# A change to a kernel

A Trainium2 kernel in raw Bass. Each change is traced through the code before it is run; then its result is given, and at the end why.

## The inputs

From the reference program:

~~~python
kernel_name = 'mk_gps_d2_gnn_r64_6ef481'
~~~

The reference program's inputs, by name, type and shape:

~~~text
x: float32 [128, 512]
src: int32 [2048]
dst: int32 [2048]
edge_weight: float32 [2048]
L0_gnn_W_gcn: float32 [2, 512, 512]
L0_gnn_b_gcn: float32 [2, 512]
L0_gnn_W_mlp: float32 [2, 512, 512]
L0_gnn_b_mlp: float32 [2, 512]
L0_mix_Wq: float32 [512, 512]
L0_mix_Wkv: float32 [1024, 512]
L0_ffn_Wg: float32 [512, 8]
L0_ffn_W1: float32 [8, 512, 1024]
L0_ffn_b1: float32 [8, 1024]
L0_ffn_W2: float32 [8, 1024, 512]
L0_ffn_b2: float32 [8, 512]
L1_gnn_W: float32 [512, 512]
L1_gnn_b: float32 [512]
L1_gnn_diffusion_weights: float32 [4]
L1_mix_W_qkv: float32 [512, 1536]
L1_mix_W_out: float32 [512, 512]
L1_mix_b_out: float32 [512]
L1_ffn_gate_w: float32 [512, 16]
L1_ffn_routing_bias: float32 [16]
L1_ffn_w1: float32 [16, 512, 1365]
L1_ffn_w2: float32 [16, 512, 1365]
L1_ffn_w3: float32 [16, 1365, 512]
L1_ffn_sw1: float32 [512, 1365]
L1_ffn_sw2: float32 [512, 1365]
L1_ffn_sw3: float32 [1365, 512]
~~~

## The kernel

This version passes the check below. Parts that the changes do not touch are left out, as marked.

~~~python
import numpy as np
import concourse.bass as bass
from concourse import mybir
ALU = mybir.AluOpType
ACT = mybir.ActivationFunctionType
AX_X = mybir.AxisListType.X
F32 = mybir.dt.float32
F32R = mybir.dt.float32r
I32 = mybir.dt.int32
P = 128
D = 512
KT = D // P
# ... lines 13 to 16 left out
DH = D // HEADS
PAIRS = HEADS // 2
PW = 2 * (DH + 1)
# ... lines 20 to 22 left out
EG = P // TOP0
GROUPS = E0 // EG
CHUNKS0 = F0 // D
E1 = 16
K1 = 4
F1 = 1365
NE = E1 + 1
# ... lines 30 to 36 stand in the diff
FEW = P // 2
HALVES = P // FEW
CW = -(-F1 // (2 * HALVES)) * 2
S_OWN = CW // P
S_TAIL = CW - S_OWN * P
S_TILES = S_OWN + 1
assert S_TAIL <= FEW and HALVES * S_OWN + 1 == FT
S_CHUNK = [(0, 512), (512, CW - 512)]
S_HT = [(0, 4), (4, S_TILES - 4)]
BUSY = P * K1 // (FEW + 1)
KINDS = "D" + "SD" * BUSY + "SS"
FULL = [m for m in range(NE) if KINDS[m] == "D"]
SPARSE = [m for m in range(NE) if KINDS[m] == "S"]
assert len(KINDS) == NE and len(FULL) == 1 + BUSY and len(SPARSE) == E1 - BUSY
# ... lines 51 to 53 left out
SPREADS = [(0, 4), (4, 4), (8, E1 - BUSY - 8)]
ROUNDS = 1 + KT + len(SPREADS)
# ... lines 56 to 66 left out
HALF = [slice(0, D // 2), slice(D // 2, D)]
# ... lines 68 to 73 left out
def gps_kernel(nc, x, small_in, gcn_w, mlp_w, mlp_b, wq0, wk0, wv0, w1_0, b1_0, w2_0, b2_0,
# ... lines 75 to 82 left out
    def place(name, shape, dt, at):
        return nc.alloc_sbuf_tensor_at(name, shape, dt, offset=at)
    class Cursor:
        def __init__(self, at):
            self.at = at
        def __call__(self, name, shape, dt=F32):
            t = place(name, shape, dt, self.at)
            self.at += up32(int(np.prod(shape[1:])) * 4)
            return t
    w_set = [place(f"w_set{i}", [P, KT, EG, D], F32, slot_at(i)) for i in range(SLOTS)]
# ... lines 93 to 113 left out
    at_tail = c.at
    c = Cursor(slot_at(0))
    w1_all, w2_all = (c(f"{name}_all", [P, KT, HALVES * CW]) for name in ("w1", "w2"))
    w1_raw, w2_raw = ([t[:, k] for k in range(KT)] for t in (w1_all, w2_all))
    w3_raw = c("w3_raw", [P, FT, D])
    bout_all = c("bout_all", [P, D])
    pair_at = [c.at, c.at + size_pair, at_tail, at_tail + size_pair, slot_at(3)]
    assert c.at + 2 * size_pair <= slot_at(3) and at_tail + 2 * size_pair <= at_d
    s_hi = [place(f"s_hi{i}", [P, SLOT], F32R, at) for i, at in enumerate(pair_at)]
# ... lines 123 to 134 stand in the diff
    place_no = c("place_no", [E1, 1])
    at_place = c("at_place", [E1, E1])
    chosen = c("chosen", [P, E1])
    chosenT = c("chosenT", [E1, P])
    positionT = c("positionT", [E1, P])
    plain = c("plain", [P, E1])
    plainT = c("plainT", [E1, P])
    scaled_gate = c("scaled_gate", [P, BUSY])
    table = c("table", [P, E1], I32)
    assert c.at <= at_tail
# ... lines 145 to 158 stand in the diff
    xT_hi = d("xT_hi", [P, KT, P], F32R)
    xT_lo = d("xT_lo", [P, KT, P], F32R)
    d_rank = Cursor(at_xT)
    rank_diff = d_rank("rank_diff", [P, EG, P])
    rank_ge = d_rank("rank_ge", [P, EG, P])
    xsT = place("xsT", [P, KT, P], F32, at_xT)
# ... lines 165 to 191 left out
    rstd = d("rstd", [P, 1])
# ... lines 193 to 203 left out
    at_rank = d.at
    rank_t = [d(f"rank_t{i}", [P, E1, E1]) for i in range(2)]
    b1_rows = [place("b1_rows0", [E0, D], F32, at_x2), d("b1_rows1", [E0, D])]
    b2_rows = place("b2_rows", [E0, D], F32, at_rank)
    at_e = d.at
    h = d("h", [P, FT * P])
    act_a = d("act_a", [P, F1])
    hT_hi = d("hT_hi", [P, FT, P], F32R)
    hT_lo = d("hT_lo", [P, FT, P], F32R)
# ... lines 213 to 225 left out
    gnn_b_row = place("gnn_b_row", [1, D], F32, e.at)
# ... lines 227 to 240 left out
    assert max(d.at, e.at, f.at) <= nc.sbuf_usable_end, (d.at, e.at)
    ps = nc.alloc_psum_tensor("ps", [P, 8, 512], F32)
    def bank(i):
        return ps[:, i, :]
    def tiles(i):
        return ps[:, i, :].rearrange("p (t n) -> p t n", t=KT)
    def row_of(i):
        return ps[:, i:i + NC, :].rearrange("p b n -> p (b n)")[:, 0:F1]
    def half_tiles(i, b):
        return ps[:, i + b, HALF[0]].rearrange("p (t n) -> p t n", t=KT // 2)
    def half_bank(i):
        return ps[:, i, HALF[0]]
# ... lines 253 to 256 left out
    mix_halves = [ps[:, i, HALF[0]].rearrange("p (t n) -> p t n", t=KT // 2) for i in (0, 7)]
    mean2_ps = ps[:, 5, 0:2]
    plan = Cursor(0)
    def plan_cols(n):
        plan.at += n
        return slice(plan.at - n, plan.at)
# ... lines 263 to 266 left out
    position_at = bank(7)[:, plan_cols(E1)][:, 0:len(SPARSE)]
    gate_at = bank(7)[:, plan_cols(E1)]
    assert plan.at <= 512
    def both_halves(i):
        return ps[:, i:i + 2, HALF[0]].rearrange("p b (t n) -> p b t n", t=KT // 2)
    last_halves = [half_bank(7), half_bank(6)]
    sum_halves = [half_bank(0), half_bank(1)]
    first_gathered = bank(6)[:, 0:KT * FEW]
    rounds = [bank(i) for i in (2, 2, 2, 2, 7, 2, 7)]
# ... lines 276 to 279 left out
    def sem(name):
        return nc.alloc_semaphore(name)
# ... lines 282 to 295 left out
    xn_ready, xnT_ps, xnT_ready = sem("xn_ready"), sem("xnT_ps"), sem("xnT_ready")
# ... lines 297 to 299 left out
    q_ps, k_ps, v_ps = sem("q_ps"), sem("k_ps"), sem("v_ps")
    negq_ready, negk_ready, expq_ready, expk_ready = (sem(n) for n in ("negq_ready", "negk_ready", "expq_ready", "expk_ready"))
    qphi_ready, kphi_ready, v_ready = sem("qphi_ready"), sem("kphi_ready"), sem("v_ready")
    scale_ps, xsT_ready = sem("scale_ps"), sem("xsT_ready")
    kv_ps, kv_ready, att_ps, mix_ready = sem("kv_ps"), sem("kv_ready"), sem("att_ps"), sem("mix_ready")
    ah_ps, ah_ready, gcn_ps, gcn_ready = sem("ah_ps"), sem("ah_ready"), sem("gcn_ps"), sem("gcn_ready")
# ... lines 306 to 311 stand in the diff
    mid_ready, midT_ps, midT_ready = sem("mid_ready"), sem("midT_ps"), sem("midT_ready")
    ffn_used, unit_ps, unit_ready, ffn0_ps, x2_ready = (sem(n) for n in ("ffn_used", "unit_ps", "unit_ready", "ffn0_ps", "x2_ready"))
    mean2_ps_ready, poly_sums_ps, poly_sums_ready = sem("mean2_ps_ready"), sem("poly_sums_ps"), sem("poly_sums_ready")
    ld_gnn_b, scaled_poly_ready, zT_ps, zT_ready = sem("ld_gnn_b"), sem("scaled_poly_ready"), sem("zT_ps"), sem("zT_ready")
    x1_ready, x1_total_ready, squares_ready, gate_parts = (sem(n) for n in ("x1_ready", "x1_total_ready", "squares_ready", "gate_parts"))
    wout_sum_ready = sem("wout_sum_ready")
# ... lines 318 to 322 left out
    raw_used, hTS_ready, y_few_ready, added = (sem(n) for n in ("raw_used", "hTS_ready", "y_few_ready", "added"))
    plan_ready, plan_ps, table_ready = (sem(n) for n in ("plan_ready", "plan_ps", "table_ready"))
    rows_ready, hots_ready, gates_ready, round_ps, round_ready = (sem(n) for n in ("rows_ready", "hots_ready", "gates_ready", "round_ps", "round_ready"))
    hT_ps, hT_hi_ready, hT_lo_ready = sem("hT_ps"), sem("hT_hi_ready"), sem("hT_lo_ready")
    last_ps, sum_ps, out_ready, out_stored = sem("last_ps"), sem("sum_ps"), sem("out_ready"), sem("out_stored")
# ... lines 328 to 339 left out
    for m in range(NE + 1):
        for part, e, n in ((0, m, KT), (2, m - 1, W3_UNITS), (1, m, KT)):
            if 0 <= e < NE:
# ... lines 343 to 359 left out
    def few_no(m):
        return SPARSE.index(m)
    def own_rows(g):
        return slice(FEW * g, FEW * g + FEW)
    block = nc.Block()
    with block as blk:
        @blk.sync
        def _(sp):
# ... lines 368 to 412 left out
            for t, (to, w, landed) in enumerate(((wk1_sb, wk1, ld_k), (wq1_sb, wq1, ld_q), (wv1_sb, wv1, ld_v))):
                sp.wait_ge(ffn_used, used_of(set_no(0, 1, 1), t))
                sp.dma_start(to[:], w).then_inc(landed, 16)
# ... lines 416 to 439 left out
            sp.dma_start(bout_all[:], row(bout).to_broadcast([P, D])).then_inc(ld_l1_rows, 16)
# ... lines 441 to 447 left out
            for m in range(1, NE):
                at = FULL.index(m) - 1 if is_full(m) else BUSY + SPARSE.index(m)
                expert_now = sp.value_load(table[0:1, at:at + 1], min_val=0, max_val=E1 - 1)
# ... lines 451 to 455 left out
            next_down(NE - 1, expert_then)
            for b in range(2):
                sp.wait_ge(out_ready, b + 1)
                sp.dma_start(out[:, HALF[b]], xn[:, HALF[b]]).then_inc(out_stored, 16)
            sp.wait_ge(out_stored, 32)
        @blk.gpsimd
        def _(pool):
            pg = nc.gpsimd
            n = [0]
            def then(ins):
                n[0] += 1
                ins.then_inc(pool_seq, 1)
                pool.wait_ge(pool_seq, n[0])
# ... lines 469 to 484 left out
            def rsqrt_var(l):
                pool.wait_ge(var_ready, l + 1)
                pg.tensor_tensor(rstd[:], var_eps[:], neg_half[:], ALU.pow).then_inc(rstd_ready, 1)
# ... lines 488 to 493 left out
            def clear_pads(pairs):
                for i in pairs:
                    pg.memset(s_hi[i][:, F1:even(F1)].bitcast(F32), 0.0).then_inc(pads, 1)
                    pg.memset(s_lo[i][:, F1:even(F1)].bitcast(F32), 0.0).then_inc(pads, 1)
# ... lines 498 to 500 left out
            for k in range(KT):
                pg.tensor_copy(gate_hi[:, k], gate1_w[:, k]).then_inc(gate_parts, 1)
                pool.wait_ge(gate_parts, 2 * k + 1)
                pg.tensor_tensor(gate_lo[:, k], gate1_w[:, k], gate_hi[:, k].bitcast(F32), ALU.subtract).then_inc(gate_parts, 1)
# ... lines 505 to 509 left out
        def _(act):
# ... lines 511 to 516 left out
            def copy_xnT(l, i):
                act.wait_ge(xnT_ps, l + 1)
                a.copy(xnT[:], tiles(i)).then_inc(xnT_ready, 1)
# ... lines 520 to 525 left out
            def copy_v(l):
                act.wait_ge(v_ps, l + 1)
                v_in = bank(4).rearrange("p (h v) -> p h v", h=HEADS)
                if l == 0:
                    a.copy(v_aug[:, :, 0:DH], v_in).then_inc(v_ready, 1)
                else:
                    act.wait_ge(rstd_ready, 3)
                    a.activation(v_aug[:, :, 0:DH], v_in, ACT.Copy, scale=rstd[:]).then_inc(v_ready, 1)
            def copy_ah(i):
                act.wait_ge(ah_ps, i + 1)
                a.copy(ahT[:], tiles(1)).then_inc(ah_ready, 1)
# ... lines 537 to 541 left out
            a.copy(y[:], bank(1)).then_inc(y_ready, 1)
# ... lines 543 to 549 left out
            act.wait_ge(xn_ready, 2)
# ... lines 551 to 554 left out
            for g in range(GROUPS):
# ... lines 556 to 560 left out
                if g == 0:
                    act.wait_ge(ffn_used, used_of(set_no(g, 1, 1), KT - 1))
                    a.activation(unit_out[:], bank(2), ACT.Copy, accum_out=unit_sum[:, 0:1]).then_inc(unit_ready, 1)
            for b in range(2):
                act.wait_ge(unit_ps, b + 1)
                a.activation(unit_out[:, HALF[b]], unit_1_ps[b], ACT.Copy,
                             accum_out=unit_sum[:, 1 + b:2 + b]).then_inc(unit_ready, 1)
            for i, (_, ts) in enumerate(FIRST):
                act.wait_ge(xnT_ps, 3 + i)
                a.copy(xnT[:, ts], x_parts[i]).then_inc(xnT_ready, 1)
            act.wait_ge(var_ready, 3)
            for b in range(2):
                a.copy(x2[:, HALF[b]], x2_ps[b]).then_inc(x2_ready, 1)
            def hi_up(g, raw, landed, e):
# ... lines 575 to 577 left out
                a.copy(s_hi[pair_of(g)][:, 0:F1], raw[:, 0:F1]).then_inc(hi_ready, 1)
            def hi_w1(e, k):
                hi_up(unit_w1(e, k), w1_raw[k], ld_up[0][k // ROWS], e)
            def hi_w2(e, k):
                hi_up(unit_w2(e, k), w2_raw[k], ld_up[1][k // ROWS], e)
            def hi_w3(e, u):
# ... lines 584 to 587 left out
                a.copy(s_hi[pair_of(g)][:, 0:n * D], w3_raw[:, t0:t0 + n].rearrange("p t n -> p (t n)")).then_inc(hi_ready, 1)
            def silu(e):
# ... lines 590 to 594 left out
                a.activation(act_a[:], row_of(0), ACT.Silu, scale=rstd[:]).then_inc(act_ready, 1)
# ... lines 596 to 599 left out
            def hT_to_hi(e, c):
                act.wait_ge(hT_ps, turned(e) + c + 1)
                t0, n = HT_CHUNK[c]
                a.copy(hT_hi[:, t0:t0 + n], tiles(NC + c)[:, 0:n]).then_inc(hT_hi_ready, 1)
            def copy_hTS(e, c):
                act.wait_ge(hT_ps, turned(e) + c + 1)
                t0, n = S_HT[c]
                a.copy(hTS[:, t0:t0 + n], tiles(NC + c)[:, 0:n]).then_inc(hTS_ready, 1)
            def copy_first_gather():
                act.wait_ge(round_ps, FIRST_GATHER)
                a.copy(exS[:, :, 0:FEW], first_gathered.rearrange("p (t n) -> p t n", t=KT)).then_inc(round_ready, 1)
            def copy_gathered(k):
                act.wait_ge(round_ps, REST_GATHER + k)
                a.copy(exS[:, k, FEW:FEW * len(SPARSE)], rounds[k]).then_inc(round_ready, 1)
# ... lines 614 to 620 stand in the diff
            hi_w1(0, 1)
            act.wait_ge(zT_ps, 1)
            a.copy(zT[:], tiles(0)).then_inc(zT_ready, 1)
            exp_q(1)
            act.wait_ge(ld_wout, 16)
            for k in range(KT):
                if k > 1:
                    act.wait_ge(wout_sum_ready, k - 1)
                a.activation((xn, gnn)[k % 2][:], wout_sb[:, k, 2:2 + D], ACT.Copy, accum_out=wout_sum[:, k]).then_inc(wout_sum_ready, 1)
            for b in range(2):
                act.wait_ge(mixT_ps, 1 + b)
                a.copy(mixT[:, HALF_T[b]], mix_halves[b]).then_inc(mixT_ready, 1)
                if b == 0:
                    hi_w1(0, 2)
            act.wait_ge(x1_ready, 1)
            act.wait_ge(wout_sum_ready, KT)
            a.activation(xn[:], x1[:], ACT.Copy, accum_out=x1_total).then_inc(x1_total_ready, 1)
            hi_w1(0, 3)
            for i, (_, ts) in enumerate(FIRST):
                act.wait_ge(xnT_ps, 6 + i)
                a.copy(xT_hi[:, ts], x3_parts[i]).then_inc(x_hi_ready, 1)
            act.wait_ge(xn_ready, 7)
            act.wait_ge(x1_total_ready, 1)
            a.activation(xn[:], x3[:], ACT.Square, scale=D ** -0.5, accum_out=x3_squares).then_inc(squares_ready, 1)
            act.wait_ge(q_ps, 2)
            act.wait_ge(k_ps, 2)
            hi_w2(0, 0)
            act.wait_ge(v_ps, 2)
# ... lines 649 to 655 stand in the diff
            hi_w2(0, 3)
            silu(0)
            hi_w3(0, 0)
            copy_first_gather()
            hi_w3(0, 1)
            hi_w3(0, 2)
            hi_w3(0, 3)
            copy_gathered(0)
            for chunk in range(NC):
                hT_to_hi(0, chunk)
            copy_gathered(1)
            silu_few(1)
# ... lines 668 to 673 stand in the diff
                hi_w3(e, 1)
                hi_w3(e, 2)
                hT_to_hi(e, 0)
                hi_w3(e, 3)
                hT_to_hi(e, 1)
# ... lines 679 to 685 stand in the diff
                    hi_w2(m, 0)
                    hi_w2(m, 1)
                    silu(m)
                    hi_w2(m, 2)
                    hi_w2(m, 3)
                elif is_full(m - 1):
# ... lines 692 to 697 left out
            copy_hTS(NE - 1, 0)
            copy_hTS(NE - 1, 1)
        @blk.vector
        def _(dve):
            v = nc.vector
            n_seq = [0]
            def then(ins):
                n_seq[0] += 1
                ins.then_inc(seq, 1)
                dve.wait_ge(seq, n_seq[0])
# ... lines 708 to 711 left out
            def normalise(l, x_in):
                dve.wait_ge(rstd_ready, l + 1)
                v.tensor_scalar(xn[:], x_in, mean_var[:, 0:1], rstd[:], ALU.subtract, ALU.mult).then_inc(xn_ready, 1)
# ... lines 715 to 724 left out
            def scale_xT():
                dve.wait_ge(scale_ps, 1)
                dve.wait_ge(xnT_ready, 5)
                v.tensor_tensor(xsT[:], xnT[:], bank(2)[:, 0:P].unsqueeze(1).to_broadcast([P, KT, P]),
                                ALU.mult).then_inc(xsT_ready, 1)
            def scaled_keys():
                dve.wait_ge(k_ps, 2)
                v.tensor_scalar(neg_k[:], bank(3), rstd[:], 0.0, ALU.mult, ALU.min).then_inc(negk_ready, 1)
                then(v.tensor_scalar(k_phi[:], bank(3), rstd[:], 0.0, ALU.mult, ALU.max))
# ... lines 734 to 750 left out
            def keep_diagonal(l):
# ... lines 752 to 754 left out
                for half in range(2):
                    rows, cols = slice(DH * half, DH * half + DH), slice(PW // 2 * half, PW // 2 * half + PW // 2)
                    last = v.tensor_copy(own[rows, :, :, cols], kv[rows, :, :, cols])
                last.then_inc(kv_ready, 1)
            def attended(l):
# ... lines 760 to 764 left out
                v.tensor_tensor(mix[:].rearrange("p (b h c) -> p b h c", b=2, c=DH), o[:, :, :, 0:DH],
                                r.unsqueeze(3).to_broadcast([P, 2, HEADS // 2, DH]), ALU.mult).then_inc(mix_ready, 1)
            def attended_half(b):
# ... lines 768 to 772 left out
                v.tensor_tensor(mix[:, HALF[b]].rearrange("p (h c) -> p h c", c=DH), o[:, :, 0:DH],
                                r.unsqueeze(2).to_broadcast([P, HEADS // 2, DH]), ALU.mult).then_inc(mix_ready, 1)
# ... lines 775 to 777 left out
            def gcn_bias(layer):
                dve.wait_ge(gcn_ps, layer + 1)
                v.tensor_tensor(gcnT[:], tiles(7), gcn_bT_sb[:, layer].unsqueeze(2).to_broadcast([P, KT, P]),
                                ALU.add).then_inc(gcn_ready, 1)
            def lo_up(g, raw):
                dve.wait_ge(hi_ready, g + 1)
                pair = pair_of(g)
                v.tensor_tensor(s_lo[pair][:, 0:F1], raw[:, 0:F1], s_hi[pair][:, 0:F1].bitcast(F32), ALU.subtract).then_inc(lo_ready, 1)
            def lo_w1(e, k):
                lo_up(unit_w1(e, k), w1_raw[k])
            def lo_w2(e, k):
                lo_up(unit_w2(e, k), w2_raw[k])
            def lo_w3(e, u):
# ... lines 791 to 794 left out
                pair = pair_of(g)
                v.tensor_tensor(s_lo[pair][:, 0:n], w3_raw[:, t0:t0 + tiles_n].rearrange("p t n -> p (t n)"),
                                s_hi[pair][:, 0:n].bitcast(F32), ALU.subtract).then_inc(lo_ready, 1)
# ... lines 798 to 808 left out
            then(v.tensor_tensor(ew_lo[:], ew, ew_hi[:].bitcast(F32), ALU.subtract))
            dve.wait_ge(consts, N_CONSTS)
            cols = iota[:].unsqueeze(1).to_broadcast([P, EQ, P])
            for q in range(ET // EQ):
                def of_edge(t):
                    return t[:, EQ * q:EQ * q + EQ].bitcast(F32).unsqueeze(2).to_broadcast([P, EQ, P])
# ... lines 815 to 819 left out
                v.tensor_tensor(hot[:, :, 0], hot[:, :, 2].bitcast(F32), of_edge(ew_hi), ALU.mult)
                v.tensor_tensor(hot[:, :, 1], hot[:, :, 2].bitcast(F32), of_edge(ew_lo), ALU.mult).then_inc(hot_ready, 1)
# ... lines 822 to 829 left out
            then(v.tensor_tensor(deg[:, 2:3], deg[:, 1:2], deg[:, 3:4], ALU.mult))
            v.tensor_scalar(adj1[:], adj1[:], deg[:, 2:3], None, ALU.mult).then_inc(adj1_ready, 1)
            negative_k(0)
            dve.wait_ge(adjT_ps, 1)
            v.tensor_scalar(adjT[:], bank(5)[:, 0:P], deg[:, 2:3], None, ALU.mult)
            v.tensor_tensor(cnt[:, 1], bank(5)[:, P:2 * P], cnt[:, 0], ALU.add).then_inc(adjT_ready, 1)
            def power(k):
# ... lines 837 to 839 left out
                then(v.scalar_tensor_tensor(polyT[:], poly_a[:, k], diff_w[:, k:k + 1], polyT[:], ALU.mult, ALU.add))
# ... lines 841 to 849 left out
            v.tensor_scalar(poly_a[:, 0], cnt[:, 1], small[:, 5:6], None, ALU.mult).then_inc(poly_ready, 1)
            then(v.tensor_scalar(polyT[:], ident[:], diff_w[:, 0:1], None, ALU.mult))
# ... lines 852 to 858 left out
            v.scalar_tensor_tensor(polyT[:], poly_bank(3), diff_w[:, 3:4], polyT[:], ALU.mult, ALU.add).then_inc(poly_ready, 1)
# ... lines 860 to 868 left out
            v.tensor_scalar(small[:, 0:1], small[:, 2:3], -1.0, None, ALU.mult).then_inc(max0_ready, 1)
            dve.wait_ge(exp0_ready, 1)
            then(v.reciprocal(small[:, 3:4], small[:, 1:2]))
            v.tensor_scalar(probs0[:], probs0[:], small[:, 3:4], None, ALU.mult).then_inc(probs_ready, 1)
            dve.wait_ge(probs_bc, 1)
            def choose(g):
                every = bank(5 + g).rearrange("p (e m) -> p e m", m=P)
                own = probs0[:, EG * g:EG * g + EG]
                then(v.tensor_tensor(rank_diff[:], every, own.unsqueeze(2).to_broadcast([P, EG, P]), ALU.subtract))
                then(v.scalar_tensor_tensor(rank_ge[:], rank_diff[:], 0.0,
                                            below[:].unsqueeze(1).to_broadcast([P, EG, P]), ALU.is_ge, ALU.mult))
                then(v.scalar_tensor_tensor(rank_ge[:], rank_diff[:], 0.0, rank_ge[:], ALU.is_gt, ALU.max))
                then(v.tensor_reduce(rank0[g][:], rank_ge[:], AX_X, ALU.add))
                v.tensor_tensor(hot_tok[g][:], iota[:, 0:TOP0].unsqueeze(1).to_broadcast([P, EG, TOP0]),
                                rank0[g][:].unsqueeze(2).to_broadcast([P, EG, TOP0]), ALU.is_equal).then_inc(tok_ready, 1)
                dve.wait_ge(tok_ready, g + 1)
                v.tensor_tensor(hot_gate[g][:], hot_tok[g][:], own.unsqueeze(2).to_broadcast([P, EG, TOP0]),
                                ALU.mult).then_inc(hot_gate_ready, 1)
# ... lines 887 to 897 left out
            v.tensor_scalar(x1_sum, mean_var[:, 0:1], float(D), None, ALU.mult)
# ... lines 899 to 910 left out
            then(v.tensor_scalar(mean2, mean2_ps[:, 0:1], mean2_ps[:, 1:2], 1.0 / D, ALU.add, ALU.mult))
            for b, ts in FIRST:
# ... lines 913 to 915 left out
                v.tensor_scalar(xn[:, cols], x2_ps[b][:, own], mean2, None, ALU.subtract).then_inc(xn_ready, 1)
# ... lines 917 to 919 left out
            v.tensor_scalar(scaled_polyT, polyT[:], rstd[:], None, ALU.mult).then_inc(scaled_poly_ready, 1)
            scaled_keys()
            lo_w1(0, 0)
            lo_w1(0, 1)
# ... lines 924 to 934 left out
            lo_w1(0, 2)
            dve.wait_ge(x1_total_ready, 1)
            dve.wait_ge(wout_ps, 1)
            then(v.tensor_scalar(minus_mean3, wout_halves[0][:, 0:1], x1_total, -1.0 / D, ALU.add, ALU.mult))
            for b in range(2):
                dve.wait_ge(wout_ps, b + 1)
                v.scalar_tensor_tensor(x3[:, HALF[b]], wout_halves[b][:, 1 - b:1 - b + D // 2], minus_mean3, x1[:, HALF[b]],
                                       ALU.add, ALU.add).then_inc(xn_ready, 1)
            v.memset(h[:, F1:FT * P], 0.0)
            for i, (_, ts) in enumerate(FIRST):
                dve.wait_ge(x_hi_ready, i + 1)
                v.tensor_tensor(xT_lo[:, ts], x3_parts[i], xT_hi[:, ts].bitcast(F32), ALU.subtract).then_inc(x_lo_ready, 1)
# ... lines 947 to 949 left out
            lo_w1(0, 3)
            def gated(e):
# ... lines 952 to 956 left out
                v.scalar_tensor_tensor(h[:, 0:F1], act_a[:], gate, row_of(NC), ALU.mult, ALU.mult).then_inc(h_ready, 1)
            def gated_tails():
                for g in range(HALVES):
                    own = own_rows(g)
                    last = v.tensor_tensor(hS[own, S_OWN, FEW * g:FEW * g + S_TAIL], act_a[own, S_OWN * P:CW],
                                           few_row(NC)[own, S_OWN * P:CW], ALU.mult)
                return last
            def gated_few(e):
                dve.wait_ge(act_ready, e + 1)
                dve.wait_ge(raw_used, few_of[e, 1, KT - 1] + 1)
                dve.wait_ge(hT_ps, turned(e))
                rows = hS[:].rearrange("p t n -> p (t n)")
                v.tensor_tensor(rows[:, 0:S_OWN * P], act_a[:, 0:S_OWN * P], few_row(NC)[:, 0:S_OWN * P], ALU.mult)
                gated_tails().then_inc(h_ready, 1)
            def copy_y(e):
# ... lines 972 to 978 stand in the diff
                v.tensor_tensor(hT_lo[:, t0:t0 + n], tiles(NC + c)[:, 0:n], hT_hi[:, t0:t0 + n].bitcast(F32),
                                ALU.subtract).then_inc(hT_lo_ready, 1)
            def router_max():
                dve.wait_ge(logits_ps, 1)
                v.tensor_copy(weights1[:, 0:1], rstd[:])
                then(v.scalar_tensor_tensor(logits1[:], gate1_out, rstd[:], gate1_b, ALU.mult, ALU.add))
                then(v.reduce_max(small[:, 2:3], logits1[:], AX_X))
                v.tensor_scalar(small[:, 0:1], small[:, 2:3], -1.0, None, ALU.mult).then_inc(negmax1_ready, 1)
            def choose():
                other = logits1[:].unsqueeze(1).to_broadcast([P, E1, E1])
                own = logits1[:].unsqueeze(2).to_broadcast([P, E1, E1])
                then(v.tensor_tensor(rank_t[0][:], other, own, ALU.subtract))
                then(v.scalar_tensor_tensor(rank_t[1][:], rank_t[0][:], 0.0, below16[:], ALU.is_ge, ALU.mult))
# ... lines 992 to 994 left out
            def plan_order():
                dve.wait_ge(plan_ps, COUNTED)
                v.scalar_tensor_tensor(order_col[:], counts_col, float(E1), expert_no[0:E1], ALU.mult, ALU.subtract)
                then(v.scalar_tensor_tensor(order_row[:], counts_row, float(E1), iota[0:E1, 0:E1], ALU.mult, ALU.subtract))
# ... lines 999 to 1001 left out
                then(v.tensor_copy(chosenT[:], chosenT_ps))
                v.scalar_tensor_tensor(positionT[:], beforeT_ps, 1.0, chosenT[:], ALU.add, ALU.mult).then_inc(plan_ready, 1)
                dve.wait_ge(plan_ps, PLACED)
                v.tensor_copy(table[0:1], placed_ps).then_inc(table_ready, 1)
            def plan_tokens():
                dve.wait_ge(plan_ps, POSITIONED)
# ... lines 1008 to 1013 stand in the diff
                dve.wait_ge(plan_ready, CHOSEN)
                then(v.scalar_tensor_tensor(w, rank1[:], float(K1), w, ALU.is_lt, ALU.mult))
                then(v.tensor_reduce(small[:, 6:7], w, AX_X, ALU.add))
                then(v.reciprocal(small[:, 7:8], small[:, 6:7]))
                v.tensor_scalar(plain[:], w, small[:, 7:8], None, ALU.mult).then_inc(plan_ready, 1)
            def turned_gates():
                dve.wait_ge(plan_ps, TURNED)
                v.tensor_copy(plainT[:], plainT_ps).then_inc(plan_ready, 1)
            def plan_gates():
                each = [P, len(SPARSE), FEW]
# ... lines 1024 to 1036 stand in the diff
            v.memset(hS[:, S_OWN], 0.0)
            lo_w3(0, 0)
            gated(0)
            turned_gates()
            lo_w3(0, 1)
            plan_gates()
            hT_to_lo(0, 0)
# ... lines 1044 to 1047 left out
            def end_full(e):
                gated(e)
                lo_w3(e, 0)
                lo_w3(e, 1)
                hT_to_lo(e, 0)
                lo_w3(e, 2)
                hT_to_lo(e, 1)
                lo_w3(e, 3)
# ... lines 1056 to 1063 stand in the diff
                    lo_w2(m, 0)
                    lo_w2(m, 1)
                    copy_y(m - 1)
                    lo_w2(m, 2)
                    lo_w2(m, 3)
                elif is_full(m - 1):
                    end_full(m - 1)
# ... lines 1071 to 1073 left out
            last = NE - 1
            dve.wait_ge(added, few_no(last))
            v.scalar_tensor_tensor(x3[:], bank(6), minus_mean3, x3[:], ALU.subtract, ALU.add).then_inc(x3_ready, 1)
# ... lines 1077 to 1079 left out
            rows = hS[:].rearrange("p t n -> p (t n)")
            v.tensor_tensor(rows[:, 0:D], act_a[:, 0:D], few_row(NC)[:, 0:D], ALU.mult).then_inc(h_ready, 1)
            dve.wait_ge(raw_used, few_of[last, 1, KT - 1] + 1)
            v.tensor_tensor(rows[:, D:S_OWN * P], act_a[:, D:S_OWN * P], few_row(NC)[:, D:S_OWN * P], ALU.mult)
            gated_tails().then_inc(h_ready, 1)
            for b in range(2):
                dve.wait_ge(last_ps, b + 1)
                if b == 0:
                    dve.wait_ge(added, few_no(last))
                v.tensor_copy(y_sb[:, HALF[b]], last_halves[b]).then_inc(y_few_ready, 1)
            dve.wait_ge(x3_ready, 1)
            for b in range(2):
                dve.wait_ge(sum_ps, b + 1)
                v.tensor_tensor(xn[:, HALF[b]], sum_halves[b], x3[:, HALF[b]], ALU.add).then_inc(out_ready, 1)
        @blk.tensor
        def _(pe):
            t_ = nc.tensor
            mm = t_.matmul
            def transpose_x(l, i):
                pe.wait_ge(xn_ready, l + 1)
                for k in range(KT):
                    last = t_.transpose(tiles(i)[:, k], xn[:, P * k:P * k + P], ident[:])
                last.then_inc(xnT_ps, 1)
            def transpose_parts(rows_ready, rows, to):
                for i, (_, ts) in enumerate(FIRST):
                    pe.wait_ge(xn_ready, rows_ready[i])
                    for t in range(ts.start, ts.stop):
                        last = t_.transpose(to[i][:, t - ts.start], rows[:, P * t:P * t + P], ident[:])
                    last.then_inc(xnT_ps, 1)
            def project_q(w, rows, ms=range(KT)):
                for m in ms:
                    for k in range(KT):
                        last = mm(tiles(2)[:, m], w[:, k, P * m:P * m + P], rows[:, k], start=(k == 0), stop=(k == KT - 1))
# ... lines 1113 to 1134 left out
            def neighbours(rows, i, done, adj=adjT):
                for k in range(KT):
                    last = mm(tiles(i)[:, k], rows[:, P * k:P * k + P], adj[:], start=True, stop=True)
# ... lines 1138 to 1169 left out
            def bias2(g):
# ... lines 1171 to 1173 left out
                for b in range(2):
                    mm(unit_1_ps[b], group_rows[:, g], b2_rows[:, HALF[b]], start=True, stop=True)
            def keep_warm(steps, i):
                for _ in range(steps):
                    mm(tiles(i), ident[:], ones[:].unsqueeze(1).to_broadcast([P, KT, P]), start=True, stop=True)
# ... lines 1179 to 1238 left out
            def gather(g):
                pe.wait_ge(tok_ready, g + 1)
                for k in range(KT):
                    last = mm(tiles(1)[:, k], xn[:, P * k:P * k + P], hot_tok[g][:].rearrange("p j t -> p (j t)"),
# ... lines 1243 to 1248 left out
            def ffn_up(g, r, t):
                n = set_no(g, r, 0)
                pe.wait_ge(ld_set[n % SLOTS][t], loads_of(n))
                for j in range(EG):
                    own = slice(TOP0 * j, TOP0 * j + TOP0)
                    last = mm(bank(3 + CHUNKS0 * g + r)[own], exT[g][:, t, own], w_set[n % SLOTS][:, t, j], start=False, stop=True,
                              skip_group_check=True)
# ... lines 1256 to 1263 left out
            def ffn_down(g, r, t):
                n = set_no(g, r, 1)
                pe.wait_ge(ld_set[n % SLOTS][t], loads_of(n))
                for j in range(EG):
                    own = slice(TOP0 * j, TOP0 * j + TOP0)
                    last = mm(bank(2)[own], midT[r][:, t, own], w_set[n % SLOTS][:, t, j], start=False, stop=True,
                              skip_group_check=True)
                last.then_inc(ffn_used, 1)
            def ffn_down_halves(r, t):
# ... lines 1273 to 1275 left out
                def experts(b, js):
                    for j in js:
                        own = slice(TOP0 * j, TOP0 * j + TOP0)
                        last = mm(unit_1_ps[b][own], midT[r][:, t, own], w_set[n % SLOTS][:, t, j, HALF[b]], start=False, stop=True,
                                  skip_group_check=True)
# ... lines 1281 to 1291 left out
            def scatter_first():
                pe.wait_ge(scatter_ready, 1)
                for b in range(2):
                    mm(x2_ps[b], ident[:], x1[:, HALF[b]], start=True, stop=True)
                    pe.wait_ge(unit_ready, 1)
                    mm(x2_ps[b], scatter[0][:], unit_out[:, HALF[b]], start=False, stop=True, skip_group_check=True)
            def mean_of_x1_and_first():
                mm(mean2_ps, ident[:], sums_first, start=True, stop=True)
                mm(mean2_ps[:, 0:1], scatter[0][:], unit_sum[:, 0:1], start=False, stop=True, skip_group_check=True)
            def scatter_last(b):
                mm(x2_ps[b], scatter[1][:], unit_out[:, HALF[b]], start=False, stop=True, skip_group_check=True).then_inc(ffn0_ps, 1)
            def mean_of_last():
                mm(mean2_ps, scatter[1][:], unit_sum[:, 1:3], start=False, stop=True, skip_group_check=True).then_inc(mean2_ps_ready, 1)
            pe.wait_ge(probs_ready, 1)
            for e in range(E0):
                last = t_.transpose(ps[:, 5 + e // KT, P * (e % KT):P * (e % KT) + P],
                                    probs0[:, e:e + 1].to_broadcast([P, P]), ident[:])
# ... lines 1309 to 1359 left out
            transpose_parts((3, 4, 5), xn, x_parts)
# ... lines 1361 to 1365 left out
            t_.transpose(bank(2)[:, 0:P], rstd[:].to_broadcast([P, P]), ident[:]).then_inc(scale_ps, 1)
# ... lines 1367 to 1370 left out
            neighbours(xn, 0, zT_ps, scaled_polyT)
# ... lines 1372 to 1376 left out
            def diffused(ks, cols=slice(0, D)):
                for k in ks:
                    last = mm(bank(1)[:, cols], zT[:, k], gnn_w_sb[:, k, cols], start=False, stop=(k == KT - 1 and cols == HALF[1]))
# ... lines 1380 to 1384 left out
            diffused(range(3, KT), HALF[0])
            def transpose_mix(b):
                pe.wait_ge(mix_ready, 2 + b)
                for k in range(KT // 2):
                    at = P * (KT // 2 * b + k)
                    last = t_.transpose(mix_halves[b][:, k], mix[:, at:at + P], ident[:])
# ... lines 1391 to 1398 left out
            diffused(range(3, KT), HALF[1]).then_inc(gnn1_ps, 1)
# ... lines 1400 to 1408 left out
            transpose_parts((6, 6, 7), x3, x3_parts)
            chunks = [(c0, even(n)) for c0, n in CHUNK]
            def up_with_hi(g, i, k):
# ... lines 1412 to 1414 left out
                for c0, n in chunks:
                    for w in (s_hi[pair_of(g)], s_lo[pair_of(g)]):
                        mm(bank(i + c0 // D)[:, 0:n], xT_hi[:, k], w[:, c0:c0 + n], start=(k == 0 and w is s_hi[pair_of(g)]), stop=False)
# ... lines 1418 to 1426 left out
            def up_few(e, part, k):
                pe.wait_ge(ld_up[part][k // ROWS], 16 * (e + 1))
                w = (w1_raw, w2_raw)[part][k]
                tokens = slice(FEW * few_no(e), FEW * few_no(e) + FEW)
                for c0, n in S_CHUNK:
                    for g in range(HALVES):
                        last = mm(bank(NC * part + c0 // D)[FEW * g:FEW * g + FEW, 0:n], exS[:, k, tokens],
                                  w[:, CW * g + c0:CW * g + c0 + n], start=(k == 0), stop=(k == KT - 1), skip_group_check=True)
                last.then_inc(raw_used, 1)
            def up_last(e):
                tokens = slice(FEW * few_no(e), FEW * few_no(e) + FEW)
                for c, (c0, n) in enumerate(S_CHUNK):
                    for k in range(KT):
                        if c == 0:
                            pe.wait_ge(ld_up[1][k // ROWS], 16 * (e + 1))
                        for g in range(HALVES):
                            last = mm(bank(NC + c)[FEW * g:FEW * g + FEW, 0:n], exS[:, k, tokens],
                                      w2_raw[k][:, CW * g + c0:CW * g + c0 + n], start=(k == 0), stop=(k == KT - 1), skip_group_check=True)
# ... lines 1445 to 1450 left out
            def h_taken(m):
                if is_full(m):
                    pe.wait_ge(hT_lo_ready, NC * full_no(m) + NC)
                else:
                    pe.wait_ge(hTS_ready, len(S_HT) * few_no(m) + len(S_HT))
# ... lines 1456 to 1465 left out
            def transpose_h(e, c):
                pe.wait_ge(h_ready, e + 1 + (c if e == NE - 1 else 0))
# ... lines 1468 to 1475 left out
                last.then_inc(hT_ps, 1)
            def down(e, u):
                pe.wait_ge(lo_ready, unit_w3(e, u) + 1)
                pair = pair_of(unit_w3(e, u))
                t0, n = DOWN[u]
                for i in range(n):
# ... lines 1482 to 1491 stand in the diff
                pe.wait_ge(ld_down[u], 16 * (e + 1))
                if u == 0:
                    pe.wait_ge(y_few_ready, few_no(e)) if few_no(e) > 0 else pe.wait_ge(round_ready, ROUNDS)
                t0, n = DOWN[u]
                for i in range(t0, t0 + n):
                    t, g = i // HALVES, i % HALVES
                    if g == 0 and t in (0, KT):
                        pe.wait_ge(hTS_ready, len(S_HT) * few_no(e) + t // KT + 1)
                    own = own_rows(g) if t < S_OWN else slice(0, P)
                    last = mm(bank(7)[own], hTS[:, t, own], w3_raw[:, i], start=(t == 0), stop=(t == S_OWN), skip_group_check=True)
# ... lines 1502 to 1508 stand in the diff
                for k in range(KT):
                    mm(gate1_out, xT_hi[:, k], gate_hi[:, k], start=(k == 0), stop=False)
                    mm(gate1_out, xT_hi[:, k], gate_lo[:, k], start=False, stop=False)
                    last = mm(gate1_out, xT_lo[:, k], gate_hi[:, k], start=False, stop=(k == KT - 1))
                last.then_inc(logits_ps, 1)
            def count_chosen():
# ... lines 1515 to 1522 left out
            def place_positions():
                pe.wait_ge(plan_ready, POSITIONS)
                mm(position_at, positionT[:], at_place[:, BUSY:E1], start=True, stop=True).then_inc(plan_ps, 1)
            def turn_gates():
                pe.wait_ge(plan_ready, PLAIN)
                mm(plainT_ps, plain[:], ident[:], start=True, stop=True).then_inc(plan_ps, 1)
            def place_gates():
# ... lines 1530 to 1551 stand in the diff
                        last = mm(rounds[KT + b][FEW * g:FEW * g + FEW, P * q:P * q + P], gates[:, q0 + q], ident[:], start=True, stop=True,
                                  skip_group_check=True)
                last.then_inc(round_ps, 1)
            def first_expert():
                up_part(0, 0, 0)
                route()
                up_part(0, 0, 1)
# ... lines 1559 to 1576 left out
            for m in range(1, NE):
                if m == 1:
                    pe.wait_ge(round_ready, FIRST_GATHER)
# ... lines 1580 to 1601 left out
                if m == NE - 1:
                    h_taken(m - 1)
                    up_last(m)
                    break
                for k in range(KT):
                    up_part(m, 1, k)
                    if k == 2 and not is_full(m - 1):
# ... lines 1609 to 1614 stand in the diff
            pe.wait_ge(x3_ready, 1)
            for b in range(2):
                for i in range(FT):
                    t, g = i // HALVES, i % HALVES
                    if b == 0:
                        if i % 3 == 0:
                            pe.wait_ge(ld_down[i // 3], 16 * (last_e + 1))
                        if i == 0:
                            pe.wait_ge(y_few_ready, few_no(last_e))
                        if g == 0 and t in (0, KT):
                            pe.wait_ge(hTS_ready, len(S_HT) * few_no(last_e) + t // KT + 1)
                    own = own_rows(g) if t < S_OWN else slice(0, P)
                    last = mm(last_halves[b][own], hTS[:, t, own], w3_raw[:, i, HALF[b]], start=(t == 0), stop=(t == S_OWN),
                              skip_group_check=True)
# ... lines 1629 to 1635 stand in the diff
    padded = np.zeros((*w.shape[:-1], HALVES * CW), w.dtype)
    padded[..., :F1] = w
    return padded.reshape(*w.shape[:-2], KT, P, HALVES * CW).swapaxes(-3, -2)
def down_rows(shared, routed):
    full = np.zeros((NE, FT * P, D), shared.dtype)
    full[0, :F1] = shared
    full[1:, :F1] = routed
    dense = full.reshape(NE, FT, P, D).swapaxes(1, 2)
    halves = full[1:, :HALVES * CW].reshape(E1, HALVES, CW, D)
    few = np.zeros((E1, P, FT, D), shared.dtype)
    own = halves[:, :, :S_OWN * P].reshape(E1, HALVES, S_OWN, P, D)
    few[:, :, :HALVES * S_OWN] = own.transpose(0, 3, 2, 1, 4).reshape(E1, P, HALVES * S_OWN, D)
    for g in range(HALVES):
        few[:, FEW * g:FEW * g + S_TAIL, HALVES * S_OWN] = halves[:, g, S_OWN * P:]
# ... lines 1650 to 1686 left out
~~~

## The check

Each version is built for the chip and then run in the instruction-level simulator with its race detector on. The run must end, and the outputs must be finite and agree with the reference within bounds. A version can fail by a data race, a semaphore race, a deadlock, NaN or inf, wrong values, a read of memory that it has not written, or a refusal by the build. The simulator fills memory that was never written with NaN and refuses most reads of bytes that still belong to an earlier tile. The race detector takes semaphore waits and drains, with what follows from them, as order. Queue order serves between TensorE's matmuls and transposes, except in the row-tile case below; on another engine it does not order a compute instruction's write after an earlier compute instruction's read, whatever the distance. It also counts as data races, when nothing orders them, two engines on one PSUM bank and 32-partition quadrant, reads included; two matmuls from different row tiles of one tiling mode into one bank and quadrant; and two Pool instructions in which different Q7 cores both read or both write the same 16 partitions, the cores being counted from each operand's start partition. A wait on an engine's compute instruction covers its earlier compute instructions. Most reads of SBUF or PSUM bytes last written under another tensor's name are refused, padding included.

## Change 1, to the kernel above

~~~diff
--- before.py
+++ after.py
@@ -30,7 +30,6 @@
 CHUNK = [(0, 512), (512, 512), (1024, F1 - 1024)]
 NC = len(CHUNK)
 FT = -(-F1 // P)
-LAST_ROWS = F1 - (FT - 1) * P
 DOWN = [(0, 3), (3, 3), (6, 3), (9, FT - 9)]
 HT_CHUNK = [(0, 4), (4, 4), (8, FT - 8)]
 W3_UNITS = len(DOWN)
@@ -123,12 +122,12 @@
     s_lo = [place(f"s_lo{i}", [P, SLOT], F32R, at + SLOT * 4) for i, at in enumerate(pair_at)]
     c = Cursor(slot_at(3) + size_pair)
     exS = c("exS", [P, KT, len(SPARSE) * FEW])
-    spread = c("spread", [P, len(SPARSE), P])
-    hots = c("hots", [P, len(SPARSE), FEW])
+    spread_hi = c("spread_hi", [P, len(SPARSE) - 1, P], F32R)
+    spread_lo = c("spread_lo", [P, len(SPARSE) - 1, P], F32R)
+    spread_last = c("spread_last", [P, P])
     gates = c("gates", [P, len(SPARSE), FEW])
     hS = c("hS", [P, S_TILES, P])
     hTS = c("hTS", [P, S_TILES, P])
-    y_sb = c("y_sb", [P, D])
     order_row = c("order_row", [E1, E1])
     order_col = c("order_col", [E1, 1])
     ahead = c("ahead", [E1, E1])
@@ -145,14 +144,19 @@
     c = Cursor(pair_at[1] + size_pair)
     gate_hi = c("gate_hi", [P, KT, E1], F32R)
     gate_lo = c("gate_lo", [P, KT, E1], F32R)
+    hots = c("hots", [P, len(SPARSE), FEW], F32R)
     expert_no = c("expert_no", [P, 1])
     assert c.at <= slot_at(3)
     d = Cursor(at_d)
     x0 = d("x0", [P, D])
+    at_x1 = d.at
     x1 = d("x1", [P, D])
     at_x2 = d.at
     x2 = d("x2", [P, D])
     x3 = x0
+    rows_hi, y_hi = (place(name, [P, D], F32R, at_x1) for name in ("rows_hi", "y_hi"))
+    rows_lo, y_lo = (place(name, [P, D], F32R, at_x2) for name in ("rows_lo", "y_lo"))
+    y_sb = place("y_sb", [P, D], F32, at_x1)
     xn = d("xn", [P, D])
     xnT = d("xnT", [P, KT, P])
     at_xT = d.at
@@ -306,6 +310,7 @@
     mlp_ps, leak_ready, gnn_ready = sem("mlp_ps"), sem("leak_ready"), sem("gnn_ready")
     gate0_ps, max0_ready, exp0_ready, probs_ready = sem("gate0_ps"), sem("max0_ready"), sem("exp0_ready"), sem("probs_ready")
     probs_bc, logits_ps = sem("probs_bc"), sem("logits_ps")
+    spread_lo_ready = sem("spread_lo_ready")
     poly_ps, poly_ready = sem("poly_ps"), sem("poly_ready")
     tok_ready, hot_gate_ready, gather_ps, exT_ready = sem("tok_ready"), sem("hot_gate_ready"), sem("gather_ps"), sem("exT_ready")
     gateT_ps, scatter_ready = sem("gateT_ps"), sem("scatter_ready")
@@ -614,7 +619,8 @@
             def copy_spread(b):
                 act.wait_ge(round_ps, REST_GATHER + KT + b)
                 q0, n = SPREADS[b]
-                a.copy(spread[:, q0:q0 + n], rounds[KT + b].rearrange("p (t n) -> p t n", t=KT)[:, 0:n]).then_inc(round_ready, 1)
+                to = spread_hi[:, q0:q0 + n] if n == KT else spread_last[:].rearrange("p (a n) -> p a n", a=1)
+                a.copy(to, rounds[KT + b].rearrange("p (t n) -> p t n", t=KT)[:, 0:n]).then_inc(round_ready, 1)
             exp_k(1)
             hi_w1(0, 0)
             copy_v(1)
@@ -649,7 +655,7 @@
             act.wait_ge(gnn1_ps, 1)
             hi_w2(0, 1)
             act.wait_ge(rstd_ready, 4)
-            a.activation(xn[:], x3[:], ACT.Copy, scale=rstd[:]).then_inc(rows_ready, 1)
+            a.activation(rows_hi[:], x3[:], ACT.Copy, scale=rstd[:]).then_inc(rows_ready, 1)
             act.wait_ge(negmax1_ready, 1)
             a.activation(weights1[:, 1:1 + E1], logits1[:], ACT.Exp, bias=small[:, 0:1]).then_inc(exp1_ready, 1)
             hi_w2(0, 2)
@@ -668,6 +674,7 @@
             copy_gathered(2)
             copy_gathered(3)
             for b in range(len(SPREADS)):
+                hi_w1(2, b)
                 copy_spread(b)
             def end_full(e):
                 hi_w3(e, 0)
@@ -679,7 +686,7 @@
                 hT_to_hi(e, 2)
             for m in range(2, NE):
                 if is_full(m):
-                    for k in range(KT):
+                    for k in range(len(SPREADS) if m == 2 else 0, KT):
                         hi_w1(m, k)
                     copy_hTS(m - 1, 0)
                     copy_hTS(m - 1, 1)
@@ -972,7 +979,13 @@
                 dve.wait_ge(raw_used, few_of[e, 2, W3_UNITS - 1] + 1)
                 if few_no(e) > 0:
                     dve.wait_ge(added, few_no(e))
-                v.tensor_copy(y_sb[:], bank(7)).then_inc(y_few_ready, 1)
+                then(v.tensor_copy(y_hi[:], bank(7)))
+                v.tensor_tensor(y_lo[:], bank(7), y_hi[:].bitcast(F32), ALU.subtract).then_inc(y_few_ready, 1)
+            def spread_to_lo(b):
+                dve.wait_ge(round_ready, 1 + KT + b + 1)
+                q0, n = SPREADS[b]
+                v.tensor_tensor(spread_lo[:, q0:q0 + n], rounds[KT + b].rearrange("p (t n) -> p t n", t=KT),
+                                spread_hi[:, q0:q0 + n].bitcast(F32), ALU.subtract).then_inc(spread_lo_ready, 1)
             def hT_to_lo(e, c):
                 dve.wait_ge(hT_hi_ready, NC * full_no(e) + c + 1)
                 t0, n = HT_CHUNK[c]
@@ -1008,6 +1021,9 @@
                 each = [P, len(SPARSE), FEW]
                 v.scalar_tensor_tensor(hots[:], iota[:, 0:FEW].unsqueeze(1).to_broadcast(each), 1.0,
                                        position_at.unsqueeze(2).to_broadcast(each), ALU.add, ALU.is_equal).then_inc(hots_ready, 1)
+            def rows_to_lo():
+                dve.wait_ge(rows_ready, 1)
+                v.scalar_tensor_tensor(rows_lo[:], x3[:], rstd[:], rows_hi[:].bitcast(F32), ALU.mult, ALU.subtract).then_inc(rows_ready, 1)
             def routed_gates():
                 dve.wait_ge(exp1_ready, 1)
                 w = weights1[:, 1:1 + E1]
@@ -1024,13 +1040,14 @@
                 dve.wait_ge(plan_ps, GATED)
                 v.tensor_scalar(scaled_gate[:], gate_at[:, 0:BUSY], rstd[:], None, ALU.mult)
                 dve.wait_ge(hots_ready, 1)
-                v.tensor_tensor(gates[:], hots[:], gate_at[:, BUSY:E1].unsqueeze(2).to_broadcast(each), ALU.mult).then_inc(gates_ready, 1)
+                v.tensor_tensor(gates[:], hots[:].bitcast(F32), gate_at[:, BUSY:E1].unsqueeze(2).to_broadcast(each), ALU.mult).then_inc(gates_ready, 1)
             router_max()
             choose()
             plan_order()
             lo_w2(0, 0)
             lo_w2(0, 1)
             plan_tokens()
+            rows_to_lo()
             lo_w2(0, 2)
             lo_w2(0, 3)
             routed_gates()
@@ -1056,8 +1073,10 @@
                 hT_to_lo(e, 2)
             for m in range(2, NE):
                 if is_full(m):
-                    lo_w1(m, 0)
-                    lo_w1(m, 1)
+                    for k in range(KT // 2):
+                        lo_w1(m, k)
+                        if m == 2:
+                            spread_to_lo(k)
                     gated_few(m - 1)
                     lo_w1(m, 2)
                     lo_w1(m, 3)
@@ -1482,10 +1501,9 @@
                     t = t0 + i
                     if u == 0 and i == 0 or t % KT == 0:
                         pe.wait_ge(hT_lo_ready, NC * full_no(e) + t // KT + 1)
-                    rows = LAST_ROWS if t == FT - 1 else P
                     for a, w in ((hT_hi, s_hi), (hT_hi, s_lo), (hT_lo, s_hi)):
                         first = e == 0 and t == 0 and a is hT_hi and w is s_hi
-                        last = mm(bank(6), a[0:rows, t], w[pair][0:rows, D * i:D * i + D], start=first, stop=False,
+                        last = mm(bank(6), a[:, t], w[pair][:, D * i:D * i + D], start=first, stop=False,
                                   skip_group_check=True)
                 last.then_inc(used, 1)
             def down_few(e, u):
@@ -1502,7 +1520,10 @@
                 last.then_inc(raw_used, 1)
             def add_few(e):
                 pe.wait_ge(y_few_ready, few_no(e) + 1)
-                mm(bank(6), spread[:, few_no(e)], y_sb[:], start=False, stop=(e == NE - 2), skip_group_check=True).then_inc(added, 1)
+                q = few_no(e)
+                for parts, y in ((spread_hi, y_hi), (spread_hi, y_lo), (spread_lo, y_hi)):
+                    last = mm(bank(6), parts[:, q], y[:], start=False, stop=(e == NE - 2 and parts is spread_lo), skip_group_check=True)
+                last.then_inc(added, 1)
             def route():
                 pe.wait_ge(x_hi_ready, len(FIRST))
                 pe.wait_ge(x_lo_ready, len(FIRST))
@@ -1530,22 +1551,27 @@
                 pe.wait_ge(plan_ready, PLAIN_T)
                 mm(gate_at, plainT[:], at_place[:], start=True, stop=True).then_inc(plan_ps, 1)
             def gather_first():
-                pe.wait_ge(rows_ready, 1)
+                pe.wait_ge(rows_ready, 2)
                 pe.wait_ge(hots_ready, 1)
-                pe.wait_ge(xn_ready, 7)
                 for k in range(KT):
-                    last = mm(first_gathered[:, FEW * k:FEW * k + FEW], xn[:, P * k:P * k + P], hots[:, 0], start=True, stop=True)
+                    for rows in (rows_hi, rows_lo):
+                        last = mm(first_gathered[:, FEW * k:FEW * k + FEW], rows[:, P * k:P * k + P], hots[:, 0],
+                                  start=(rows is rows_hi), stop=(rows is rows_lo))
                 last.then_inc(round_ps, 1)
             def gather_few(k):
                 if k == 0:
                     pe.wait_ge(act_ready, 1)
                 else:
                     pe.wait_ge(round_ready, k + 1)
-                mm(rounds[k], xn[:, P * k:P * k + P], hots[:, 1:len(SPARSE)].rearrange("p q n -> p (q n)"),
-                   start=True, stop=True).then_inc(round_ps, 1)
+                for rows in (rows_hi, rows_lo):
+                    last = mm(rounds[k], rows[:, P * k:P * k + P], hots[:, 1:len(SPARSE)].rearrange("p q n -> p (q n)"),
+                              start=(rows is rows_hi), stop=(rows is rows_lo))
+                last.then_inc(round_ps, 1)
             def spread_few(b):
                 pe.wait_ge(gates_ready, 1)
                 pe.wait_ge(round_ready, KT + b)
+                if b == 2:
+                    pe.wait_ge(spread_lo_ready, 1)
                 q0, n = SPREADS[b]
                 for q in range(n):
                     for g in range(HALVES):
@@ -1609,6 +1635,7 @@
                         add_few(m - 1)
                 if m == 1:
                     pe.wait_ge(round_ready, ROUNDS)
+                    pe.wait_ge(spread_lo_ready, 2)
             last_e = NE - 1
             for c in range(len(S_HT)):
                 transpose_h(last_e, c)
@@ -1629,7 +1656,7 @@
                 last.then_inc(last_ps, 1)
             for b in range(2):
                 pe.wait_ge(y_few_ready, few_no(last_e) + 1 + b)
-                mm(sum_halves[b], spread[:, few_no(last_e)], y_sb[:, HALF[b]], start=True, stop=True).then_inc(sum_ps, 1)
+                mm(sum_halves[b], spread_last[:], y_sb[:, HALF[b]], start=True, stop=True).then_inc(sum_ps, 1)
 def by_tile(w):
     return np.ascontiguousarray(w.reshape(-1, P, w.shape[-1]).transpose(1, 0, 2))
 def up_rows(w):
~~~

### Trace

1. The hunks in order:
   - `LAST_ROWS` goes.
   - `spread` becomes `spread_hi`/`spread_lo` (8 slots, F32R) and `spread_last`. `hots` moves after `gate_lo` as F32R.
   - `rows_hi`, `y_hi`, `y_sb` lie on `at_x1`; `rows_lo`, `y_lo` lie on `at_x2`.
   - New semaphore `spread_lo_ready`.
   - `copy_spread` has two targets. `rows_hi` replaces `xn` as ScalarE's row output.
   - `hi_w1(2, b)` now precedes each `copy_spread(b)`.
   - `copy_y` splits bank 7 in two. `spread_to_lo` and `rows_to_lo` are new, and `hots` gets a bitcast.
   - `down` uses all 128 rows, `add_few` three matmuls, the gathers two.
   - Waits are added in `spread_few` and after m == 1. The last sum reads `spread_last`.

2. Constants. BUSY = 128*4//65 = 7, so KINDS has 17 letters: FULL = 0, 2, ..., 14 and SPARSE = 1, 3, ..., 13, 15, 16, nine of them. SPREADS = (0,4), (4,4), (8,1). `add_few` runs for e up to 15, `few_no` 0..7, inside eight slots; expert 16 has `few_no` 8 and uses `spread_last`. For b = 2, n = 1, and `spread_last` viewed as [P,1,P] matches the source [P,1,P]. Indices agree.

3. Space. After slot 3, 4608 bytes of `spread`, 2304 of `hots` and 2048 of `y_sb` leave, and 4096 + 4096 + 512 arrive: 256 bytes fewer. In the other region `hots` adds 9*64*4 = 2304. CW = 684, so w1 and w2 take 21888 each, w3 22528, bout 2048: 68352. SLOT is left out; at 1536 words a pair is 12288, and two reach 92928. TOP0 is left out too; 32 fits the transposes into banks 5 and 6 and makes three slots 98304. The cursor then ends at 92928 + 512 + 2304 + 32 = 95776, below the assert.

4. Full rows in `down`. Does tile 10 bring unwritten rows 85..127? `v.memset(h[:, F1:FT * P], 0.0)` fills the columns, and `hT_to_hi` already copies all 128 partitions of each tile. `down_rows` starts from `np.zeros((NE, FT * P, D)...)`, so the padded weights are zero, and `hi_w3` copies every partition of `w3_raw`. The extra products are 0*0.

5. `rows_hi` over x1. Can ScalarE overwrite x1 while it is read? VectorE's x3 instructions read x1 and raise `xn_ready` to 6 and 7; ScalarE waits for 7. ScalarE's own x1 read raises `x1_total_ready`, on which it waits as well. Earlier TensorE reads of x1 precede `ffn0_ps` and the later chain. Closed.

6. `rows_lo` over x2. The x1 that follows x2 reaches VectorE again through `x1_ready`, ScalarE and `x1_total_ready`, before `rows_to_lo`. The exact x2 reader is left out, but x1 depends on it. `rows_to_lo` waits `rows_ready` 1, so `rows_hi`, and `rstd` through ScalarE's `rstd_ready` 4, are settled. It raises `rows_ready` to 2, the value `gather_first` waits for; the dropped `xn_ready` 7 wait is implied, as ScalarE waited for it.

7. Gathers. For each k, `rows_hi` starts and `rows_lo` follows at once on the same columns, so the next k's start clears bits only after the group has closed. The Trainium skill's PSUM page states that a start matmul clears bits and not data, so finished columns stay. N = 64 and 8*64 = 512, one bank. All operands are F32R. `hots` holds 0 or 1 exactly, and the two parts restore the row closely.

8. `round_ready` values. First gather 1, gathers 2..5, spreads 6, 7, 8. `spread_to_lo(b)` waits 1+4+b+1 = 6 and 7, after the matching ScalarE copy. Bank 7 (b = 0): can ScalarE's `copy_spread(2)` or TensorE touch it while VectorE reads? `spread_few(2)` now waits `spread_lo_ready` 1. Bank 2 (b = 1): the later TensorE work waits `spread_lo_ready` 2 after m == 1; sparse expert 1 writes banks 0, 1, 3, 4 for its ups. ScalarE's copies in between lie in other banks. The collision that the Trainium skill's PSUM page warns of needs one bank and quadrant, and none is left unordered in the printed lines.

9. Cycle check on the new `hi_w1(2, b)` order. `spread_few(2)` needs `spread_to_lo(0)`, which needs `lo_w1(2,0)` and `copy_spread(0)`, both behind `hi_w1(2,0)`. With 12 units per full expert and five pairs, unit 12 reuses the pair of unit 7, a w2 unit of expert 0 consumed in expert 0's ups. Its load needs only expert 1's w1 matmuls, which need the first gather. Units 13 and 14 reuse pairs 3 and 4, the w3 units 0 and 1 of expert 0, read by `down(0,0)` and `down(0,1)`. The end of m == 1 waits ROUNDS = 8, so those downs must come before it; their place is in left-out lines. No printed line puts them after. `spread_to_lo(0)` and `(1)` precede `gated_few(1)` on VectorE, and no input of theirs comes from `gated_few(1)`. No cycle in print.

10. Unit order. `hi_ready` counts ScalarE units in order: the w3 units of expert 0 come before `hi_w1(2,0..2)`, then the loop starts at k = 3. So 12..15 stay monotone.

11. `copy_y`. `y_hi` is followed by `then`, so the subtraction reads settled bytes, with one PSUM input. Next time round `added >= few_no(e)` covers all three matmuls, since the increment sits on the last. Bank 7 is rewritten after `y_few_ready`, which the subtraction raises. First `y_hi` over `rows_hi`: the `raw_used` wait on `down_few` covers TensorE's earlier gathers. `y_sb` over `y_hi` waits `added` 8.

12. Numbers. `add_few` takes hi·hi, hi·lo, lo·hi; only lo·lo is dropped, a tiny term. `stop` falls on `spread_lo` of e = 15. The last sum has both operands F32.

13. Weighing. No fault is found. The riskiest access is `spread_to_lo` reading banks 7 and 2 beside TensorE, closed by `if b == 2: pe.wait_ge(spread_lo_ready, 1)` and `pe.wait_ge(spread_lo_ready, 2)`. The remaining exposure is a deadlock through left-out TensorE order. A pass is expected.

Verdict before the run: it passes the check (chance of passing: 77 in 100).

### Result

The version passed the check. It also gave the right result on a Trainium2 chip.

## Why change 1 passed

A near version deadlocked:

~~~text
DeadlockException: Deadlock detected!
simulate(): machine quiescent with 18 timeline(s) still parked — deadlock:
  Core 0: PE waits for DVE, DVE waits for ACT, ACT waits for PE.
  Core 0: PE is stuck at I-3094 (Matmult, kernel.py:1578): spread_lo_ready (Sem189) is 0 and must be >= 1. DVE I-1995 (TensorTensor, kernel.py:986) would add 1, but comes 2 instructions after I-1991, where DVE is stuck; 1 more instruction would add to it.
  Core 0: DVE is stuck at I-1991 (TensorTensor, kernel.py:791): hi_ready (Sem227) is 12 and must be >= 13. ACT I-1287 (TensorCopy, kernel.py:583) would add 1, but comes 2 instructions after I-1284, where ACT is stuck; 83 more instructions would add to it.
[cut]
~~~

From that version to this one:

~~~diff
--- before.py
+++ after.py
@@ -675,4 +675,5 @@
             copy_gathered(3)
             for b in range(len(SPREADS)):
+                hi_w1(2, b)
                 copy_spread(b)
             def end_full(e):
@@ -686,5 +687,5 @@
             for m in range(2, NE):
                 if is_full(m):
-                    for k in range(KT):
+                    for k in range(len(SPREADS) if m == 2 else 0, KT):
                         hi_w1(m, k)
                     copy_hTS(m - 1, 0)
@@ -1073,9 +1074,8 @@
             for m in range(2, NE):
                 if is_full(m):
-                    lo_w1(m, 0)
-                    lo_w1(m, 1)
-                    if m == 2:
-                        spread_to_lo(0)
-                        spread_to_lo(1)
+                    for k in range(KT // 2):
+                        lo_w1(m, k)
+                        if m == 2:
+                            spread_to_lo(k)
                     gated_few(m - 1)
                     lo_w1(m, 2)
~~~

The weakest place is the loop that the new `spread_lo_ready` wait could close. `spread_few(2)` must wait for `spread_to_lo(0)`, since both use bank 7. On VectorE `spread_to_lo(0)` follows `lo_w1(2, 0)`, which needs `hi_ready` 13, from `hi_w1(2, 0)`, after the 12 units of expert 0. ScalarE in turn can finish `copy_spread(2)` only after `spread_few(2)`.

Here `hi_w1(2, b)` stands before `copy_spread(b)`, so units 12, 13 and 14 are issued before ScalarE parks on the third spread. VectorE takes `lo_w1(2, 0)`, then `spread_to_lo(0)` at `round_ready` 6, and TensorE goes on.

The near version had all three `copy_spread` calls before `hi_w1(2, 0)`. Its message shows the loop: TensorE at `spread_lo_ready` 0 of 1, VectorE at `hi_ready` 12 of 13, ScalarE stuck two instructions before the one that would raise it, likely in `copy_spread(2)`. The code's queue order and waits decide this. By the printed lines the ScalarE reorder alone opens the loop, since unit 13 also precedes `copy_spread(2)`; the VectorE interleaving alone would not, as `lo_w1(2, 0)` still needs unit 12. Neither half alone was run.

The trace in hindsight. The forecast was right. Step 9 decided it: it followed `spread_few(2)` to `spread_to_lo(0)`, `lo_w1(2,0)` and `hi_w1(2,0)`, and found no cycle. It never said outright that `hi_w1(2, 0)` precedes `copy_spread(2)`, the edge that opens the loop. Step 9's pair reuse and the place of expert 0's downs rested on left-out lines, and step 3's `SLOT` and `TOP0` were guesses. The pass settles the deadlock doubt and that the space asserts hold; it does not confirm the guessed values.

To carry over. When a new wait makes TensorE depend on VectorE work queued behind a ScalarE product, check that ScalarE issues that product before its own wait on that TensorE step.
